# A change to a kernel

A Trainium2 kernel in Tile. Each change is traced through the code before it is run; then its result is given, and at the end why.

## The inputs

From the reference program:

~~~python
kernel_name = 'mk_xattn_ffn_d1_seqx_r4_fa3e8d'
~~~

The reference program's inputs, by name, type and shape:

~~~text
x: float32 [8, 256, 512]
fside_S2_0: float32 [256]
ctx_2048: float32 [8, 256, 512]
L0_xattn_k: float32 [32, 512]
L0_ffn_gate_w: float32 [8, 512]
L0_ffn_shared_wg: float32 [704, 512]
L0_ffn_shared_wu: float32 [704, 512]
L0_ffn_shared_wd: float32 [512, 704]
L0_ffn_exp_wg: float32 [8, 352, 512]
L0_ffn_exp_wu: float32 [8, 352, 512]
L0_ffn_exp_wd: float32 [8, 512, 352]
~~~

## The kernel

This version passes the check below. Parts that the changes do not touch are left out, as marked.

~~~python
from contextlib import ExitStack
import concourse.bass as bass
import concourse.tile as tile
from concourse import mybir
from concourse.masks import make_identity
from concourse._compat import with_exitstack
F32 = mybir.dt.float32
I32 = mybir.dt.int32
AF = mybir.ActivationFunctionType
ALU = mybir.AluOpType
AX = mybir.AxisListType
PE = mybir.EngineType.PE
P = 128
B, D, L = 8, 256, 512
NH = 8
H = D // NH
NT = 16
R = D // NT
NTOK = NT * P
NLB = L // P
NCHUNK = 4
TPC = NT // NCHUNK
TC = TPC * P
NEXP = 8
# ... lines 25 to 27 left out
NSF = 6
LAST = SFF % P
SEVEN = 3
HT = TC // 2
NGU = 2 * NLB * FF
NWD = len(F_TILES) * L
Q = 32
NQ = P // Q
# ... lines 36 to 38 left out
NPURE, NMIX, NCOND = 26, NEXP, 16
NSURE, NHALF = NPURE + NMIX, NMIX + NCOND
NBLK = NPURE + NHALF
HP = P // 2
SIN, SOUT = (0, 0, 1, 1), (0, 1, 1, 0)
BIN, BOUT = (1, 3, 0, 2), (0, 2, 1, 3)
# ... lines 45 to 49 left out
H9 = 10
# ... lines 51 to 55 left out
def tile_xattn_moe(
# ... lines 57 to 64 left out
    sgu: bass.AP,
# ... lines 66 to 69 left out
):
    nc = tc.nc
    V, G, A, T, S = nc.vector, nc.gpsimd, nc.scalar, nc.tensor, nc.sync
    ctx.enter_context(tc.manual_schedule())
    PS = bass.MemoryType.PSUM
    def pool(name, bufs=1, stack=ctx, **kw):
        return stack.enter_context(tc.tile_pool(name=name, bufs=bufs, **kw))
    shared_scope, conv_scope, ps_scope = ExitStack(), ExitStack(), ExitStack()
    const = pool("const")
    small = pool("small", 2)
# ... lines 80 to 86 left out
    def load_tile(t):
        if t < NT:
            x1[t] = cvp.tile([P, L], F32, tag="x1", name=f"x1_{t}")
            S.dma_start(out=x1[t], in_=xv[t])
            ctxT[t] = cvp.tile([P, NLB + 2, B, R], F32, tag="ctx", name=f"ctxT_{t}", bufs=CTXBUFS)
            S.dma_start(out=ctxT[t], in_=cT[t])
    def load_residual(t):
        if 0 <= t < NT:
            x2[t] = shp.tile([P, L], F32, tag="x2", name=f"x2_{t}", bufs=9)
            S.dma_start(out=x2[t], in_=x[t])
    def load_toeplitz(h):
        if h < H:
            tzs[h] = cvp.tile([P, NTZ], F32, tag="tz", name=f"tz_{h}", bufs=TZBUFS)
            S.dma_start(out=tzs[h], in_=toep[h])
# ... lines 101 to 106 left out
    A.activation(const.tile([P, 1], F32, name="table_first"), ones[:, :1], AF.Sqrt)
# ... lines 108 to 112 left out
    S.dma_start(out=skip_sb, in_=skip.partition_broadcast(P))
    gw_sb = const.tile([P, NLB, 32], F32, name="gw_sb")
    G.memset(gw_sb, 0.0)
    S.dma_start(out=gw_sb[:, :, :NEXP], in_=gwT.rearrange("(k p) e -> p k e", p=P))
# ... lines 117 to 133 left out
    def iota(name, n, step, mult, base=0, dtype=F32):
        t = const.tile([P, n], dtype, name=name)
        G.iota(
# ... lines 137 to 139 left out
            channel_multiplier=mult,
# ... lines 141 to 143 left out
    tokoff = iota("tokoff", NT, P, 1, base=-NTOK)
# ... lines 145 to 148 left out
    xv_d = [dram.tile([P, L], F32, name=f"xv_d{t}") for t in range(NT)]
# ... lines 150 to 154 left out
    S.dma_start(out=table.rearrange("(p c) f -> p (c f)", p=P), in_=zero[:, : 2 * NCOL])
    S.dma_start(out=xn_d[NTOK:, :], in_=zero)
    S.dma_start(out=out[NTOK:, :], in_=zero)
    entries = const.tile([P, NCHUNK, TPC, 2, 2], F32, name="entries")
    masks = []
    for n in range(2):
# ... lines 161 to 163 left out
        masks.append(const.tile([P, 2 * TPC + 1, NEXP], F32, name=f"mask{n}"))
        G.memset(masks[n], 0.0)
    wshd = shp.tile([P, NSF, L], F32, name="wshd")
    wst_d = [dram.tile([P, 14 * P], F32, name=f"wst_d{ft}") for ft in range(NSF - 1)]
    raw, ups = {}, {}
    def raw_load(ft):
        tag, n = ("hT", NSF * TC) if ft % 2 == 0 else ("tb", 4 * TC)
        whole = shp.tile([P, n], F32, tag=tag, name=f"raw_{ft}")
        raw[ft] = whole[:, : 14 * P]
        S.dma_start(out=raw[ft][:, : 8 * P], in_=sgu[:, ft * 8 * P : (ft + 1) * 8 * P])
    def raw_sums(ft):
        def q(n):
            return raw[ft][:, n * 2 * P : (n + 1) * 2 * P]
        G.tensor_tensor(q(4), q(2), q(3), ALU.add)
# ... lines 178 to 180 left out
    def raw_store(ft):
        S.dma_start(out=wst_d[ft], in_=raw.pop(ft))
    def load_up(n):
        if n >= NCHUNK * NSF:
            return
        c, ft = divmod(n, NSF)
        if c >= SEVEN and ft in (2, 3):
            if ft == 2:
                both = shp.tile([P, 2, 8, P], F32, tag="tb", name=f"wst_{c}")
                ups[n], ups[n + 1] = both[:, 0], both[:, 1]
            w = ups[n]
        else:
            w = ups[n] = shp.tile([P, 14, P], F32, tag="wst", name=f"wst_{c}_{ft}", bufs=2)
# ... lines 194 to 202 stand in the diff
        )
        for half in range(2):
            S.dma_start(
                out=wshd[half * LAST : (half + 1) * LAST, NSF - 1], in_=sd[(NSF - 1) * P :]
            )
    def stats(mv, n, src):
        st = small.tile([P, V.BN_STATS_DIM], F32, tag="st", name=f"st{n}")
        V.bn_stats(st, src)
        V.bn_aggr(mv, st)
    eps = const.tile([P, 1], F32, name="eps")
    G.memset(eps, EPS)
    def root(n, var, scale):
        r = small.tile([P, 1], F32, tag="rstd", name=f"rstd{n}", bufs=3)
        A.activation(r, var, AF.Sqrt, scale=scale, bias=eps)
        return r
    def sums_of(src, scratch, n):
        mean = small.tile([P, 1], F32, tag="mean", name=f"mean{n}")
        var = small.tile([P, 1], F32, tag="var", name=f"var{n}")
        A.activation(scratch, src, AF.Identity, accum_out=mean)
# ... lines 222 to 231 stand in the diff
        nb = small.tile([P, 1], F32, tag="nb", name=f"nb{n}", bufs=3)
        V.scalar_tensor_tensor(nb, mv[:, 0:1], -1.0, r, ALU.mult, ALU.mult)
        return r, nb
    def normed(xn, src, rb):
        A.activation(xn, src, AF.Identity, scale=rb[0], bias=rb[1])
    def transposed(dst, src, n):
        pt = ps_tp.tile([P, NLB, P], F32, tag="tp", name=f"pt{n}")
        for k in range(NLB):
            T.transpose(pt[:, k, :], src[:, k * P : (k + 1) * P], ident)
        A.copy(dst, pt)
    vT, convT, xfT, xn1, xn2 = {}, {}, {}, {}, {}
    def make_first_vT():
        vT[0] = cvp.tile([P, NLB, B, R], F32, tag="vT", name="vT_0")
        xn = xn1.pop(0)
# ... lines 246 to 249 left out
        first = BIN.index(0)
        for at in slice(first, first + 1), slice(0, first), slice(first + 1, NLB):
            A.copy(vT[0][:, at].rearrange("p k b r -> p k (b r)"), pt[:, at])
    def make_vT(t):
        vT[t] = cvp.tile([P, NLB, B, R], F32, tag="vT", name=f"vT_{t}")
        transposed(vT[t].rearrange("p k b r -> p k (b r)"), xn1.pop(t), f"v_{t}")
    xq = {}
    def quarters(key, rows_d):
        xq[key] = cvp.tile([P, NQ, P], F32, tag="xq", name=f"xq_{key[0]}{key[1]}", bufs=3)
        for q in range(NQ):
            S.dma_start(
                out=xq[key][q * Q : (q + 1) * Q],
                in_=rows_d[:, q * P : (q + 1) * P].rearrange("(c b) m -> b c m", b=Q),
            )
    def squares_T(dst, key):
        V.transpose(
            dst.rearrange("p k (c b) -> p c k b", b=Q),
            xq.pop(key).rearrange("p c (k a) -> p c k a", a=Q),
        )
    ahead = {}
    def first_sums(t):
        if t >= NT:
            return
        xn1[t] = cvp.tile([P, NQ, NLB, Q], F32, tag="xn1", name=f"xn1_{t}", bufs=2)
        ahead[t] = sums_of(x1[t], xn1[t].rearrange("p s k a -> p (s k a)"), f"1_{t}")
# ... lines 275 to 284 stand in the diff
    def square_vT(t):
        vT[t] = cvp.tile([P, NLB, B, R], F32, tag="vT", name=f"vT_{t}")
        squares_T(vT[t].rearrange("p k b r -> p k (b r)"), ("v", t))
    def second_norm(t, rb):
        xn = cvp.tile([P, L], F32, tag="xn2", name=f"xn2_{t}", bufs=2)
        normed(xn, x2[t], rb)
        A.dma_start(out=xn_d[t * P : (t + 1) * P, :], in_=xn)
        if t < NT - 1:
            return
        xn2[t] = cvp.tile([P, NLB, NQ, Q], F32, tag="xn1", name="xn2_kqa", bufs=2)
        A.copy(xn2[t], xn.rearrange("p (q k a) -> p k q a", q=NQ, a=Q))
    def xfT_of(t):
        c, i = divmod(t, TPC)
        if i == 0:
            xfT[c] = shp.tile([P, NLB, TPC, P], F32, tag="xfT", name=f"xfT_{c}", bufs=2)
        return xfT[c][:, :, i, :]
    def square_xfT(t):
        squares_T(xfT_of(t), ("f", t))
    def make_xfT(t):
        transposed(xfT_of(t), xn2.pop(t).rearrange("p k q a -> p (k q a)"), f"f_{t}")
# ... lines 305 to 308 left out
    def make_kv(h):
        if h >= H:
# ... lines 311 to 313 left out
        for mb in range(NLB):
            at = BIN.index(mb)
            G.tensor_tensor(
                kv[:, at],
                vT[t][:, at, :, cols].unsqueeze(2).to_broadcast([P, B, NH, NH]),
                ctxT[t][:, at, :, cols].unsqueeze(3).to_broadcast([P, B, NH, NH]),
                ALU.mult,
            )
        kvs[h] = kv
        if h >= H9:
            ks = rows.tile([P, L], F32, tag="xg", name=f"ks_{h}")
            flat = kv.rearrange("p k b j i -> p k (b j i)")
            G.tensor_tensor(ks, flat[:, BIN.index(0)], flat[:, BIN.index(1)], ALU.add)
            td = cvp.tile([P, 2, P], F32, tag="td", name=f"td_{h}", bufs=2)
# ... lines 328 to 334 stand in the diff
            ks, td = kss.pop(h)
            same = ps_tp.tile([P, L], F32, tag="tp", name=f"same_{h}")
        pss = {
            n: ps_acc.tile([P, 2, B, NH, NH], F32, tag="acc", name=f"cv_{h}_{n}")
            for n in ((1, 0) if nine else (0, 1))
        }
        places = [BOUT.index(lb) for lb in range(NLB)]
        banks = [pss[n // 2][:, n % 2].rearrange("p b j i -> p (b j i)") for n in places]
        half = slice(0, HP), slice(HP, P)
        whole = slice(0, P)
        others = [0, 1, 1, 2] if nine else [0, 1, 2, 3]
        total = [[n + 1 + (half_of != SOUT[lb]) for half_of in range(2)] for lb, n in enumerate(others)]
        left = [list(n) for n in total]
        def product(lb, w, x, cols=whole):
            here = [n for n in range(2) if cols.start <= n * HP < cols.stop]
            first = left[lb][here[0]] == total[lb][here[0]]
            for n in here:
                left[lb][n] -= 1
            return T.matmul(
                banks[lb][cols],
                lhsT=w,
                rhs=x,
                start=first,
                stop=all(left[lb][n] == 0 for n in here),
            )
        def of(at, n=2, rows=whole):
            return tz[rows, at * HP : (at + n) * HP]
        def diagonal():
            def corner(lb, same_in, same_out):
# ... lines 364 to 366 left out
                return product(lb, of(at, 1, half[n]), kv[half[n], BIN.index(lb)], cols)
            for lb in range(NLB):
                ins = corner(lb, False, False)
            for lb in range(NLB):
                corner(lb, True, True)
            tc.add_manual_dep(
                T.nop().ins,
                ins.ins.name,
                mybir.DependencyInfo(mybir.DependencyClass.Sync, mybir.DependencyReason.DATA),
                reason="two halves of the array add to one place of a bank",
# ... lines 377 to 381 left out
        elif not nine:
            order = [None, (0, 2), (1, 2), (0, 1), (0, 3), (1, 3), (2, 3)]
        else:
            order = [(0, 1), (2, 3)]
            T.matmul(same, lhsT=of(TZ_AT[0, 2]), rhs=ks, start=True, stop=True)
            again, turned = [
                rows.tile([P, L], F32, tag="xg", name=f"{name}_{h}") for name in ("same", "turned")
            ]
            for n in range(2):
                A.copy(turned[half[n]], same[half[1 - n]])
            A.copy(again, same)
            boths[h] = {2: again, 3: turned}
        for pair in order:
            if pair is None:
                diagonal()
            else:
                mb, lb = pair
                product(lb, of(TZ_AT[pair]), kv[:, BIN.index(mb)])
# ... lines 400 to 405 stand in the diff
        t, cols = head_cols(h)
        if t not in convT:
            convT[t] = cvp.tile([P, NLB, B, R], F32, tag="conv", name=f"convT_{t}", bufs=2)
        for i, lb in enumerate(BOUT[2 * n : 2 * n + 2]):
            if lb in boths.get(h, ()):
                bank = ps[:, i].rearrange("p b j i -> p (b j i)")
                V.tensor_tensor(bank, bank, boths[h].pop(lb), ALU.add)
        prod = cvp.tile([P, 2 * B, NH, NH], F32, tag="prod", name=f"prod_{h}_{n}", bufs=1)
        two = slice(2 * n, 2 * n + 2)
        V.tensor_tensor(
            prod,
            ps.rearrange("p k b j i -> p (k b) j i"),
            ctxT[t][:, 2 + 2 * n : 4 + 2 * n, :, cols]
            .rearrange("p k b i -> p (k b) i")
            .unsqueeze(2)
            .to_broadcast([P, 2 * B, NH, NH]),
            ALU.mult,
        )
        V.tensor_reduce(
            convT[t][:, two, :, cols].rearrange("p k b j -> p (k b) j"), prod, AX.X, ALU.add
        )
    skips, sums = {}, {}
    BY_HEAD = "p k b (h i) -> p (k b h) i"
    def skip_products(h):
        if h >= H:
# ... lines 431 to 434 left out
        G.tensor_tensor(
# ... lines 436 to 438 left out
            ALU.mult,
        )
    def skip_sum(t):
        if t >= NT:
            return
        n = 2 * B * 2
        sums[t] = small.tile([P, 3 * n], F32, tag="w", name=f"w_{t}")
        V.tensor_reduce(
            sums[t][:, : 2 * n], skips[t].rearrange(BY_HEAD, i=NH), AX.X, ALU.add
        )
    def skip_turn(t):
        if t >= NT:
            return
        n = 2 * B * 2
        for half in range(2):
            A.copy(
                sums[t][half * HP : (half + 1) * HP, 2 * n :],
                sums[t][(1 - half) * HP : (2 - half) * HP, :n],
            )
    def skip_spread(t):
        if t >= NT:
            return
        G.tensor_tensor(
            skips[t].rearrange(BY_HEAD, i=NH),
            ctxT[t][:, 2:].rearrange(BY_HEAD, i=NH),
            sums.pop(t)[:, 2 * B * 2 :].unsqueeze(2).to_broadcast([P, NLB * B * 2, NH]),
            ALU.mult,
        )
    def add_skip(t):
        V.tensor_tensor(convT[t], convT[t], skips.pop(t), ALU.add)
# ... lines 469 to 474 left out
    def residual_squares(t):
        rt = rows.tile([P, NQ, NLB, Q], F32, tag="xT", name=f"rt_{t}", bufs=3)
        V.transpose(
            rt,
            convT[t].rearrange("p k b r -> p k (b r)").rearrange("p k (j b) -> p j k b", b=Q),
        )
        S.dma_start(out=cv_d[t], in_=rt.rearrange("p j k a -> p (j k a)"))
        rd = rows.tile([P, NQ, NLB, Q], F32, tag="xT", name=f"rd_{t}", bufs=3)
        for j in range(NQ):
            S.dma_start(
# ... lines 485 to 488 left out
    def add_residual(t):
# ... lines 490 to 492 left out
        V.tensor_tensor(x2[t], x2[t], res.pop(t), ALU.add)
    def add_residual_T(t):
        ps = res.pop(t).rearrange("p k (i a) -> p k i a", a=Q)
        v = x2[t].rearrange("p (i k a) -> p k i a", i=NQ, a=Q)
        V.tensor_tensor(v, v, ps, ALU.add)
    lg, plT, picks = {}, {}, {}
    scatters = []
    def route_logits(c):
# ... lines 501 to 509 left out
        lg[c] = small.tile([P, TC], F32, tag="lg", name=f"lg_{c}")
        A.copy(lg[c], pl)
# ... lines 512 to 518 left out
    def route_scores(c):
        logit = small.tile(shape, F32, tag="logit", name=f"logit_{c}")
        V.tensor_reduce(
# ... lines 522 to 524 left out
            ALU.add,
        )
        A.activation(plT[c][:, :, :NEXP], logit, AF.Sigmoid)
    def route_pick(c):
        def rt(name, s=shape, dtype=F32):
            return small.tile(s, dtype, tag=name, name=f"{name}_{c}")
        ps = plT.pop(c)
# ... lines 532 to 534 left out
        best = rt("best", [P, TPC])
        top, sel = [], []
        for n in range(2):
            src = left if n else score
            top.append(rt(f"top{n}", [P, TPC]))
            sel.append(rt(f"sel{n}"))
            V.tensor_reduce(top[n], src, AX.X, ALU.max)
            V.tensor_tensor(key, src, along(top[n]), ALU.is_equal)
            V.tensor_tensor(key, key, rank.unsqueeze(1).to_broadcast(shape), ALU.mult)
            V.tensor_reduce(best, key, AX.X, ALU.max)
            V.tensor_tensor(sel[n], key, along(best), ALU.is_equal)
            if n == 0:
                V.scalar_tensor_tensor(left, sel[0], -2.0, score, ALU.mult, ALU.add)
        second, den = pt(3, 1)[:, :, 0], ps[:, :, 3 * 32 + 1]
        V.tensor_reduce(second, left, AX.X, ALU.max)
        V.tensor_tensor(den, top[0], second, ALU.add)
        V.tensor_scalar(den, den, 1e-20, 1.0 / SCALE, ALU.add, ALU.mult)
        V.reciprocal(den, den)
        entry = entries[:, c]
        for n in range(2):
            V.tensor_tensor(entry[:, :, n, 1], top[n], den, ALU.mult)
        mask = masks[c % 2]
        V.tensor_tensor(key, key, along(best), ALU.is_equal)
        V.tensor_tensor(mask[:, TPC : 2 * TPC], sel[0], key, ALU.add)
        picks[c] = (sel, entry, mask)
    ranks = {}
    def route_ranks(c):
        _, _, mask = picks[c]
        ps = ps_tp.tile([P, TPC + 1, NEXP], F32, tag="tp", name=f"rk_{c}")
# ... lines 564 to 572 left out
    def route_places(c):
        def rt(name, s=shape, dtype=F32):
            return small.tile(s, dtype, tag=name, name=f"{name}_{c}")
        sel, entry, _ = picks.pop(c)
        ps = ranks.pop(c)
        pos = ps[:, :TPC]
        V.tensor_tensor(pos, pos, place.unsqueeze(1).to_broadcast(shape), ALU.add)
        V.tensor_tensor(place, place, ps[:, TPC], ALU.add)
        for n in range(2):
            at, to = rt("at"), rt(f"to{n}", [P, TPC], I32)
            V.tensor_tensor(at, pos, sel[n], ALU.mult)
            with nc.allow_low_precision(reason="whole numbers below 2**14"):
                V.tensor_reduce(to, at, AX.X, ALU.add)
            for i in range(TPC):
                ins = G.indirect_dma_start(
                    out=table,
                    out_offset=bass.IndirectOffsetOnAxis(ap=to[:, i : i + 1], axis=0),
# ... lines 590 to 594 left out
                tc.declare_no_dep(ins.ins, group="table", reason="no two rows have one place")
                tc.add_to_no_dep_group("table", ins.ins)
                scatters.append(ins)
    hTs, tbs = {}, {}
    owed = []
    def token_sums(c, engine):
        tb = tbs[c] = shp.tile([P, 4, 2, HT], F32, tag="tb", name=f"tb_{c}")
        b11, b12, b21, b22 = [
            xfT[c][:, k : k + 2].rearrange("p k i t -> p k (i t)")[:, :, n : n + HT]
            for k in (0, 2)
            for n in (0, HT)
        ]
        t1, t2, t3, t4 = [tb[:, n] for n in range(4)]
        engine.tensor_tensor(t1, b12, b11, ALU.subtract)
# ... lines 609 to 615 stand in the diff
            hTs[c] = shp.tile([P, NSF, TC], F32, tag="hT", name=f"hT_{c}")
        pair = ps_acc.tile([P, 2, TC], F32, tag="acc", name=f"gu_{c}_{ft}")
        first, second = slice(0, HT), slice(HT, TC)
# ... lines 619 to 682 stand in the diff
        rhs = [xfT[c][:, k].rearrange("p i t -> p (i t)") for k in range(NLB)]
        pair = ps_acc.tile([P, 2, TC], F32, tag="acc", name=f"gu_{c}_{ft}")
        def product(n):
            ps = pair[:, n]
            for k in range(NLB):
                T.matmul(
                    ps, lhsT=w7[:, n * NLB + k], rhs=rhs[k], start=(k == 0), stop=(k == NLB - 1)
                )
            return ps
        if ft < NSF - 1:
            w = P
            g, u = product(0), product(1)
        else:
            w = LAST
            g = product(0)
            u = g[w:]
# ... lines 699 to 704 stand in the diff
                V.tensor_tensor(hTs[c][:, ft, :], sg, u, ALU.mult)
                return
            for half in range(2):
                V.tensor_tensor(
                    by_half(hTs[c][half * w : (half + 1) * w, ft], half),
                    by_half(sg[:w], half),
                    by_half(u, half),
                    ALU.mult,
                )
        owed.append(rest)
    def by_half(a, half):
        return a.rearrange("p (i h t) -> p i h t", h=2, t=P)[:, :, half]
# ... lines 717 to 724 stand in the diff
        ps = both[-1][:, i % 2]
        for ft in range(NSF - 1):
            T.matmul(
                ps,
                lhsT=hTs[c][:, ft, i * P : (i + 1) * P],
                rhs=wshd[:, ft, :],
                start=(ft == 0),
                stop=False,
            )
        pair.append((t, ps))
        if i % 2 == 0:
            return
        for half, (tt, pp) in enumerate(pair):
            at = slice(half * LAST, (half + 1) * LAST)
            j = tt - c * TPC
            T.matmul(
                pp,
                lhsT=hTs[c][at, NSF - 1, j * P : (j + 1) * P],
                rhs=wshd[at, NSF - 1, :],
# ... lines 744 to 746 left out
        ready = pair[:]
        pair.clear()
        def rest():
            for tt, pp in ready:
                V.tensor_tensor(x2[tt], pp, x2[tt], ALU.add)
                S.dma_start(out=out[tt * P : (tt + 1) * P, :], in_=x2[tt])
        owed.append(rest)
    def down_steps(c, i, n):
        for j in range(i, i + n):
            down_step(c, j)
    steps = []
    for c in range(NCHUNK):
# ... lines 759 to 767 stand in the diff
        V.tensor_tensor(place, place, base, ALU.subtract)
        counts = small.tile([P, TC], F32, tag="lg", name="counts")
        full = counts[:, : NEXP * CPE].rearrange("p (e i) -> p e i", i=CPE)
        V.tensor_tensor(
            full,
            place.unsqueeze(2).to_broadcast([P, NEXP, CPE]),
            thresh.unsqueeze(1).to_broadcast([P, NEXP, CPE]),
            ALU.is_gt,
        )
        nblk = g("nblk", [P, NEXP])
        V.tensor_reduce(nblk, full, AX.X, ALU.add)
        V.tensor_scalar_max(nblk, nblk, 1.0)
        ends = g("ends", [P, 2 * NEXP])
        V.tensor_copy(ends[:, 0:1], nblk[:, 0:1])
        for e in range(1, NEXP):
            V.tensor_tensor(ends[:, e : e + 1], ends[:, e - 1 : e], nblk[:, e : e + 1], ALU.add)
        gap = g("gap", [P, NEXP])
        V.tensor_scalar(gap, nblk, -1.0, float(CPE), ALU.mult, ALU.add)
# ... lines 786 to 795 left out
        with nc.allow_low_precision(reason="whole numbers below 8"):
            V.tensor_reduce(ek, past[:, :, : NEXP - 1], AX.X, ALU.add)
        V.tensor_tensor(past, past, gap.unsqueeze(1).to_broadcast(full_k), ALU.mult)
        col = g("col", [P, NPURE])
        V.tensor_reduce(col, past, AX.X, ALU.add)
        V.tensor_tensor(col, col, blockno, ALU.add)
# ... lines 802 to 804 left out
    def half_experts(nblk, ends):
        odd = g("odd", [P, NEXP])
        V.scalar_tensor_tensor(odd, nblk, -float(P), place, ALU.mult, ALU.add)
        V.tensor_scalar(odd, odd, float(HP), None, ALU.is_gt)
        V.tensor_scalar(ends[:, :NEXP], ends[:, :NEXP], 2.0, None, ALU.mult)
        V.tensor_scalar(nblk, nblk, 2.0, None, ALU.mult)
        begin = g("begin", [P, 1])
        V.tensor_scalar_max(begin, ends[:, NEXP - 1 : NEXP], 2.0 * NPURE)
        for e in range(NEXP):
            at = NEXP + e
            V.tensor_tensor(
                ends[:, at : at + 1],
                ends[:, at - 1 : at] if e else begin,
                odd[:, e : e + 1],
                ALU.add,
            )
        skip_by = g("skip_by", [P, 2 * NEXP])
        most = NEXP - 1
        V.tensor_scalar(skip_by[:, :NEXP], nblk, -1.0, float(HALVES), ALU.mult, ALU.add)
        V.tensor_tensor(skip_by[:, NEXP:-1], skip_by[:, :most], nblk[:, 1:], ALU.add)
        V.tensor_tensor(skip_by[:, NEXP:-1], skip_by[:, NEXP:-1], odd[:, :most], ALU.subtract)
        turn = skip_by[:, most:NEXP]
        V.tensor_scalar(turn, turn, nblk[:, 0:1], ends[:, most:NEXP], ALU.add, ALU.add)
        V.tensor_scalar(turn, turn, begin, -float(HALVES * NEXP), ALU.subtract, ALU.add)
        V.memset(skip_by[:, -1:], 4096.0)
        segs = [P, NHALF, 2 * NEXP]
        past = small.tile([P, TC], F32, tag="lg", name="past_half")[:, : NHALF * 2 * NEXP]
# ... lines 832 to 838 left out
        V.tensor_tensor(past, past, skip_by.unsqueeze(1).to_broadcast(segs), ALU.mult)
        half = g("half", [P, NHALF])
        V.tensor_reduce(half, past, AX.X, ALU.add)
        V.tensor_tensor(half, half, halfno, ALU.add)
# ... lines 843 to 850 left out
        with nc.allow_low_precision(reason="whole numbers below 8"):
            V.tensor_reduce(eh, past[:, :, : NEXP - 1], AX.X, ALU.add)
        any_half = g("any_half", [P, 2, NHALF])
        for n in range(2):
            V.tensor_scalar(any_half[:, n], half, float(-n), lane2, ALU.add, ALU.is_equal)
# ... lines 856 to 860 left out
    def load_table():
        tab = const.tile([P, P, 2], F32, name="tab")
        second, first = slice(HP, P), slice(0, HP)
        by_block = table.rearrange("(k b) f -> k b f", b=P)
        most = P - 16
        for p0, p1, to, k0, half in (
            (0, P, first, 0, second),
            (0, most, second, 1, first),
            (most, P - 1, second, most + 1, first),
            (P - 1, P, second, 0, first),
        ):
            ins = S.dma_start(out=tab[p0:p1, to], in_=by_block[k0 : k0 + p1 - p0, half])
            for s in scatters:
                tc.add_manual_dep(
                    ins.ins,
                    s.ins.name,
# ... lines 877 to 879 left out
                    reason="the table's rows come from all of them",
# ... lines 881 to 884 left out
    gate = g("gate", [P, NBLK])
    def lay_rows(to, ps, name, at=slice(0, P)):
        spare = g(name, [P, to.shape[1]])
        V.tensor_scalar(spare[at], ps, 0.0, lane[at], ALU.is_equal, ALU.mult)
        V.scalar_tensor_tensor(to, ps, float(NTOK), spare[at], ALU.add, ALU.add)
    def slots(tab, pick):
        ps = ps_tp.tile([P, 2, NPURE], F32, tag="tp", name="slots_ps")
# ... lines 892 to 894 left out
        V.tensor_copy(gate[:, :NPURE], ps[:, 1, :])
    def half_slots(any_half, first_half):
        ps = ps_tp.tile([P, 3, NHALF], F32, tag="tp", name="halves_ps")
# ... lines 898 to 907 left out
        for at, f, to in ((1, 0, 0), (1, 1, 1), (0, 0, 2)):
            T.matmul(
                ps[halves[at], to, :NMIX],
# ... lines 911 to 915 left out
        for n, m in enumerate((NHALF, NMIX)):
            at, cols = halves[n], slice(NPURE, NPURE + m)
            lay_rows(row[at, cols], ps[at, 0, :m], f"spare_{n}", at)
            V.tensor_copy(gate[at, cols], ps[at, 1, :m])
        lay_rows(second_row, ps[halves[0], 2, :NMIX], "spare_2", halves[0])
    def first_of_all(t):
        mv = small.tile([P, V.BN_AGGR_DIM], F32, tag="mv", name=f"mvp_{t}")
        stats(mv, f"p_{t}", x1[t])
        xn1[t] = cvp.tile([P, L], F32, tag="xn1", name=f"xn1_{t}", bufs=2)
        r = root(f"p_{t}", mv[:, 1:2], 1.0)
        V.reciprocal(r, r)
        V.tensor_scalar(xn1[t], x1.pop(t), mv[:, 0:1], r, ALU.subtract, ALU.mult)
    first_of_all(0)
    warm = ps_acc.tile([P, 2, L], F32, tag="acc", name="warm")[:, 0, : 2 * P]
    def fill(n):
        for _ in range(n):
# ... lines 932 to 934 left out
    fill(FILL)
    make_kv(0)
    first_of_all(1)
    make_kv(1)
    skip_products(0)
    skip_products(1)
    lane2 = iota("lane2", 1, 0, 2)
    blockno = iota("blockno", NPURE, 1, 0)
    halfno = iota("halfno", NHALF, 1, 0, base=2 * NPURE)
    thresh = iota("thresh", CPE, P, 0, base=P)
    expert_thresh = iota("expert_thresh", NEXP - 1, HALVES, 0, base=HALVES)
# ... lines 946 to 960 stand in the diff
    def step():
        nonlocal done
        _, f, *a = next(todo)
        f(*a)
        done += 1
    for h in range(H):
        t, odd = divmod(h, 2)
        load_toeplitz(h + 2)
        if not odd:
            load_tile(t + 3)
# ... lines 971 to 1008 stand in the diff
                residual_squares(t - 1)
            if t + 1 < NT:
                square_vT(t + 1)
            if t > 1 and not picks_here:
                square_xfT(t - 2)
        if picks_here:
            route_pick(c)
        if c >= 0 and r == 4:
            route_places(c)
# ... lines 1018 to 1028 stand in the diff
        if odd:
            skip_spread(t)
        make_kv(h + 2)
        skip_products(h + 2)
        for f, ft in raw_plan.get(h, ()):
            if f is not raw_load:
                f(ft)
        if r == 0 and 0 <= c < SEVEN:
# ... lines 1037 to 1047 stand in the diff
            if r == 1:
                route_T(c)
            if r == 3:
                route_ranks(c)
    last_t, last_c = NT - 1, NCHUNK - 1
    settle()
    add_skip(last_t)
    square_xfT(last_t - 1)
    step()
    residual_T(last_t)
    settle()
    add_residual(last_t)
    mv = small.tile([P, V.BN_AGGR_DIM], F32, tag="mv", name="mv_last")
    stats(mv, "2_last", x2[last_t])
    second_norm(last_t, rstd_of(mv, "_last"))
# ... lines 1063 to 1067 left out
    for e in range(NEXP):
        S.dma_start(out=wgu_sb[:, e], in_=egu[e])
    step()
    assert done == len(steps) - NSF - TPC - 1
    route_logits(last_c)
    settle()
# ... lines 1074 to 1077 left out
    settle()
# ... lines 1079 to 1084 left out
    settle()
    for n in range(4):
        step()
        settle()
# ... lines 1089 to 1091 left out
    settle()
# ... lines 1093 to 1095 left out
    def send_late():
        while late:
            send, *half = late.pop()
# ... lines 1099 to 1102 left out
    def gather(b):
        n = rows_in(b)
        own = rows if b < NSURE else spare
        picked = own.tile([P, L], F32, tag="picked", name=f"picked_{b}", bufs=2 if b < NSURE else 1)
# ... lines 1107 to 1115 left out
        S.dma_start(out=picked_d, in_=picked[:n])
        picked_ds[b] = picked_d
    def bring(b):
        n, picked_d = rows_in(b), picked_ds.pop(b)
        xgs[b] = (rows if b < NSURE else spare).tile([P, NQ, P], F32, tag="xg", name=f"xg_{b}")
        for q in range(NQ):
            S.dma_start(
# ... lines 1123 to 1125 left out
    def load_ek(b):
        i = b - NPURE
        e = nc.values_load(
            ek[0:1, b : b + 1] if i < 0 else eh[0:1, i : i + 1], engines=[PE], min_val=0,
            max_val=NEXP - 1 if i >= 0 else min(b, NEXP - 1),
            skip_runtime_bounds_check_because="an expert is a count of at most seven",
        )
        eks[b] = [(slice(0, P if i < 0 else HP), e)]
        if 0 <= i < NMIX:
            eks[b].append((slice(HP, P), i))
    def weights(sb, b, e, at, n):
        most = NEXP if b >= NPURE else min(b + 1, NEXP)
        w = sb[:, :most].rearrange("p e f -> p (e f)")
        at = e * sb.shape[2] + at
        return w[:, at : at + n] if isinstance(e, int) else w[:, bass.ds(at, n)]
    def block_T(b):
        own = (rows, 3) if b < NSURE else (spare, 1)
        nq = rows_in(b) // Q
        xTs[b] = own[0].tile([P, NLB, NQ, Q], F32, tag="xT", name=f"xT_{b}", bufs=own[1])
        V.transpose(
            xTs[b][:, :, :nq].rearrange("p k c b -> p c k b"),
            xgs.pop(b)[:, :nq].rearrange("p c (k a) -> p c k a", a=Q),
# ... lines 1148 to 1159 left out
    for k in range(TPC):
        step()
        settle()
# ... lines 1163 to 1168 left out
    def load_wd(e):
# ... lines 1170 to 1172 left out
        S.dma_start(
            out=wde[:, 0:2, :], in_=ed[e, 0 : 2 * P].rearrange("(t p) d -> p t d", p=P)
        )
        S.dma_start(out=wde[: FF - 2 * P, 2, :], in_=ed[e, 2 * P : FF])
# ... lines 1177 to 1185 left out
    def block_up(k, last):
        n = rows_in(k)
        ps = (ps_b if k < NSURE else ps_spare).tile([P, 2, L], F32, tag="up", name=f"up_{k}")
# ... lines 1189 to 1199 left out
        A.activation(hk[:n], ps[:n, 0, :FF], AF.Silu)
        xTs.pop(k)
        if not last:
            V.tensor_tensor(hk[:n], hk[:n], ps[:n, 1, :FF], ALU.mult)
            hs[k] = hk
            return
        hp = blk.tile([P, NF, NQ, Q], F32, tag="hp", name=f"hp_{k}", bufs=1)
        for q0, q1, n in ((0, NQ - 1, NF), (NQ - 1, NQ, NF - 1)):
            squares = slice(q0 * NF * Q, (q0 * NF + (q1 - q0) * n) * Q)
            V.tensor_tensor(
# ... lines 1210 to 1212 left out
                ALU.mult,
            )
        hs[k] = hp
    def last_hT(k):
        hp = hs.pop(k).rearrange("p t q a -> p (t q a)")
        pt = ps_y.tile([P, NF, P], F32, tag="dn", name=f"hT_ps_{k}")
        hT = blk.tile([P, NF, NQ, Q], F32, tag="hT", name=f"hTb_{k}")
        for ft, (f0, fw) in enumerate(F_TILES):
            T.transpose(pt[:fw, ft], hp[:, f0 : f0 + fw], ident)
        A.copy(hT[:, : NF - 1].rearrange("p t c b -> p t (c b)"), pt[:, : NF - 1])
        V.tensor_copy(hT[:fw, NF - 1].rearrange("p c b -> p (c b)"), pt[:fw, NF - 1])
        hTb[k] = hT
    def block_hT(k):
        hk = hs.pop(k)
# ... lines 1227 to 1237 left out
    def block_down(k):
        if k < NSURE:
            ps = ps_y.tile([P, L], F32, tag="dn", name=f"y_{k}")
        else:
            ps = ps_spare.tile([P, 2, L], F32, tag="up", name=f"y_{k}")[:, 0]
        hT = hTb.pop(k)
        for ft, (_, fw) in enumerate(F_TILES):
# ... lines 1245 to 1252 left out
        y = (blk if k < NSURE else spare).tile([P, L], F32, tag="y", name=f"ys_{k}", bufs=4 if k < NSURE else 1)
        n = rows_in(k)
        A.activation(y[:n], ps[:n], AF.Copy, scale=gate[:n, k : k + 1])
        def send(at, index, col):
            G.indirect_dma_start(
# ... lines 1258 to 1265 left out
                compute_op=ALU.add,
            )
        send(eks[k][0][0], row, k)
        if len(eks[k]) > 1:
            late.append((send, slice(HP, P), second_row, k - NPURE))
    more = nc.values_load(
        used[0:1, 0:1], min_val=2 * NPURE, max_val=2 * NPURE + NHALF,
        skip_runtime_bounds_check_because="the rows fill at most so many halves",
# ... lines 1274 to 1307 left out
def _orders():
    import numpy as np
    l = np.arange(L).reshape(NLB, 2, HP)
    ins = [l[mb, ::-1] if SIN[mb] else l[mb] for mb in BIN]
    outs = [l[lb, ::-1] if SOUT[lb] else l[lb] for lb in BOUT]
    ins, outs = [np.concatenate(o).reshape(L) for o in (ins, outs)]
    return ins, outs, outs.reshape(NLB, NQ, Q).transpose(1, 0, 2).reshape(L)
def _laid_out(a):
# ... lines 1316 to 1318 left out
    ins, outs, rows = _orders()
# ... lines 1320 to 1324 left out
    ins, outs = np.argsort(rows)[ins], np.argsort(rows)[outs]
    lag = np.arange(HP)[None, :] - np.arange(HP)[:, None]
    padded = np.concatenate([np.zeros((H, P), np.float32), a["L0_xattn_k"]], axis=1)
# ... lines 1328 to 1334 left out
    x = a["x"].reshape(B, NT, R, L).transpose(1, 0, 2, 3).reshape(NT, P, L)
    c = a["ctx_2048"].reshape(B, NT, R, L)
    c = np.concatenate([c[..., ins], c[..., outs[2 * P :]]], axis=-1).reshape(B, NT, R, NLB + 2, P)
# ... lines 1338 to 1343 left out
    sgu = np.concatenate([w.transpose(1, 0, 2).reshape(P, -1) for w in cols], axis=1)
# ... lines 1345 to 1349 left out
    return {
        "x": x,
        "xv": x[..., ins],
# ... lines 1353 to 1356 left out
        "sgu": sgu,
# ... lines 1358 to 1361 left out
def kernel(**inputs):
# ... lines 1363 to 1368 left out
    for name, a in given.items():
        a = _np.ascontiguousarray(a)
        arrays[f"in_{name}_dram"] = a
        args.append(
            nc.dram_tensor(
# ... lines 1374 to 1376 left out
    args.append(nc.dram_tensor("out_0_dram", (NTOK + P, L), F32, kind="ExternalOutput").ap())
# ... lines 1378 to 1380 left out
    o = r.results[0]["out_0_dram"][:NTOK, _np.argsort(_orders()[2])].reshape(NT, B, R, L)
    return _np.ascontiguousarray(o.transpose(1, 0, 2, 3)).reshape(B, D, L)
~~~

## The check

Each version is built for the chip and then run in the instruction-level simulator with its race detector on. The run must end, and the outputs must be finite and agree with the reference within bounds. A version can fail by a data race, a semaphore race, a deadlock, NaN or inf, wrong values, a read of memory that it has not written, or a refusal by the build. The simulator fills memory that was never written with NaN and refuses most reads of bytes that still belong to an earlier tile. Tile gives a tile its slot at its first write; tiles of one tag take their slots in the order in which the code first writes them, while other ready work may be reordered; a deadlock over slots is found when the kernel is built.

## Change 1, to the kernel above

~~~diff
--- before.py
+++ after.py
@@ -194,9 +194,11 @@
         flat = w.rearrange("p n m -> p (n m)")
         if ft == NSF - 1 or c >= SEVEN:
             m = (8 if ft < NSF - 1 else 4) * P
-            A.dma_start(out=flat[:, :m], in_=sgu[:, ft * 8 * P : ft * 8 * P + m])
+            (S if c < SEVEN else A).dma_start(
+                out=flat[:, :m], in_=sgu[:, ft * 8 * P : ft * 8 * P + m]
+            )
         else:
-            A.dma_start(out=flat, in_=wst_d[ft])
+            S.dma_start(out=flat, in_=wst_d[ft])
     def load_shared():
         S.dma_start(
             out=wshd[:, : NSF - 1], in_=sd[: (NSF - 1) * P].rearrange("(t p) d -> p t d", p=P)
@@ -222,10 +224,10 @@
         A.mul(mean, mean, -1.0 / L)
         A.activation(scratch, src, AF.Square, bias=mean, accum_out=var)
         return mean, var
-    def bias_of(n, mean, r):
+    def bias(n, mean, r, sign):
         nb = small.tile([P, 1], F32, tag="nb", name=f"nb{n}", bufs=3)
-        A.mul(nb, mean, r)
-        return r, nb
+        V.tensor_scalar(nb, mean, r, sign, ALU.mult, ALU.mult)
+        return nb
     def rstd_of(mv, n):
         r = root(n, mv[:, 1:2], 1.0)
         V.reciprocal(r, r)
@@ -275,10 +277,13 @@
     def first_root(t):
         mean, var = ahead[t]
         ahead[t] = mean, root(f"1_{t}", var, 1.0 / L)
-    def first_norm(t):
+    def first_bias(t):
         mean, r = ahead.pop(t)
         V.reciprocal(r, r)
-        rb = bias_of(f"1_{t}", mean, r)
+        rb = r, bias(f"1_{t}", mean, r, 1.0)
+        ahead[t] = rb
+    def first_norm(t):
+        rb = ahead.pop(t)
         xn = xn1.pop(t)
         normed(xn, x1.pop(t).rearrange("p (k s a) -> p s k a", s=NQ, a=Q), rb)
         A.dma_start(out=xv_d[t], in_=xn.rearrange("p s k a -> p (s k a)"))
@@ -328,7 +333,7 @@
             tb = tzs[h][:, : 4 * P].rearrange("p (n m q) -> p n m q", n=2, m=2)
             G.tensor_tensor(td, tb[:, :, 0], tb[:, :, 1], ALU.subtract)
             kss[h] = ks, td
-    def conv_products(h):
+    def conv_products(h, between=None):
         kv, tz = kvs.pop(h).rearrange("p k b j i -> p k (b j i)"), tzs.pop(h)
         nine = h >= H9
         if nine:
@@ -400,6 +405,8 @@
         if nine:
             product(3, td[:, 0], kv[:, BIN.index(0)])
             diagonal()
+            if between:
+                between()
             product(2, td[:, 1], kv[:, BIN.index(1)])
         return pss
     def weigh(h, n, ps):
@@ -609,7 +616,8 @@
         engine.tensor_tensor(t2, b22, t1, ALU.subtract)
         engine.tensor_tensor(t4, b21, t2, ALU.subtract)
         engine.tensor_tensor(t3, b22, b12, ALU.subtract)
-    def seven_step(c, ft):
+    begun = {}
+    def begin_seven(c, ft):
         n = c * NSF + ft
         w = ups.pop(n)
         if ft == 0:
@@ -619,64 +627,75 @@
         p11, p12, p21, p22 = [pair[:, n, at] for n in range(2) for at in (first, second)]
         g = shp.tile([P, TC], F32, tag="g", name=f"g_{c}_{ft}", bufs=2)
         u = hTs[c][:, ft, :]
+        tb = tbs[c]
         def rhs(k, at):
             return xfT[c][:, k : k + 2].rearrange("p k i t -> p k (i t)")[:, :, at]
-        tb = tbs[c]
-        copied, others = [], []
-        for i, (ps, a, b, copy) in enumerate((
-            (p22, 0, rhs(0, first), g[:, first]),
-            (p12, 4, tb[:, 0], u[:, second]),
-            (p22, 5, tb[:, 1], g[:, second]),
-            (p11, 1, rhs(2, first), None),
-            (p12, 6, rhs(2, second), None),
-            (p21, 3, tb[:, 3], None),
-            (p22, 2, tb[:, 2], u[:, first]),
-        )):
-            bank = ps is p11 or ps is p12
+        products, copied = {0: [], 1: []}, {0: [], 1: []}
+        def free_of(ins, others):
+            for other in others:
+                tc.declare_no_dep(ins.ins, other.ins, reason="it is of the other bank")
+        def product(bank, ps, a, x, start=False):
             for k in range(2):
                 ins = T.matmul(
                     ps,
                     lhsT=w[:, 2 * a + k],
-                    rhs=b[:, k],
-                    start=i < 2 and k == 0,
+                    rhs=x[:, k],
+                    start=start and k == 0,
                     stop=k == 1,
                     skip_group_check=True,
                 )
-                for other, c_ins in copied:
-                    if other is not bank:
-                        tc.declare_no_dep(ins.ins, c_ins.ins, reason="the copy reads the other bank")
-                if i > 4:
-                    others.append(ins)
-            if i == 3:
-                load_up(n + 1)
-                if n == SEVEN * NSF - 1:
-                    load_up(n + 3)
-                    load_up(n + 4)
-            if copy is not None:
-                copied.append((bank, A.copy(copy, ps)))
-            if i == 6:
-                others.append(copied[-1][1])
-        def rest():
+                free_of(ins, copied[1 - bank])
+                products[bank].append(ins)
+        def copy(bank, to, ps):
+            ins = A.copy(to, ps)
+            free_of(ins, products[1 - bank])
+            copied[bank].append(ins)
+        def front():
+            product(1, p22, 0, rhs(0, first), True)
+            product(0, p12, 4, tb[:, 0], True)
+        def front_copies():
+            copy(1, g[:, first], p22)
+            copy(0, u[:, second], p12)
+        def back():
+            product(1, p22, 5, tb[:, 1])
+            copy(1, g[:, second], p22)
+            product(0, p11, 1, rhs(2, first))
+            product(0, p12, 6, rhs(2, second))
+            product(1, p21, 3, tb[:, 3])
+            product(1, p22, 2, tb[:, 2])
+            copy(1, u[:, first], p22)
+        def gate():
+            load_next(n)
             ins = V.tensor_tensor(pair[:, 0], pair[:, 0], g, ALU.add)
-            for i in others:
-                tc.declare_no_dep(ins.ins, i.ins, reason="it is of the other bank")
+            free_of(ins, products[1] + copied[1][-1:])
             silu = A.activation(g, pair[:, 0], AF.Silu)
-            ins = V.tensor_tensor(pair[:, 1], pair[:, 1], u, ALU.add)
-            tc.declare_no_dep(ins.ins, silu.ins, reason="it reads the other bank")
-            V.tensor_tensor(u, pair[:, 1], g, ALU.mult)
-        owed.append(rest)
+            def up():
+                ins = V.tensor_tensor(pair[:, 1], pair[:, 1], u, ALU.add)
+                free_of(ins, [silu])
+                V.tensor_tensor(u, pair[:, 1], g, ALU.mult)
+            return up
+        return front, front_copies, back, gate
+    def is_seven(c, ft):
+        return c < SEVEN and ft < NSF - 1
+    def seven_step(c, ft):
+        if (c, ft) not in begun:
+            begun[c, ft] = begin_seven(c, ft)
+            begun[c, ft][0]()
+            begun[c, ft][1]()
+        _, _, back, gate = begun.pop((c, ft))
+        back()
+        owed.append(gate)
+    def load_next(n):
+        most = SEVEN * NSF - 1
+        for m in {most: (n + 2, n + 3, n + 4), most + 1: (n + 4,), most + 2: (n + 4,)}.get(
+            n, (n + 2,) if n < most else ()
+        ):
+            load_up(m)
     def up_step(c, ft):
-        if c < SEVEN and ft < NSF - 1:
+        if is_seven(c, ft):
             seven_step(c, ft)
             return
         n = c * NSF + ft
-        if c < SEVEN:
-            load_up(n + 1)
-            if n == SEVEN * NSF - 1:
-                load_up(n + 3)
-                load_up(n + 4)
-        elif ft in (1, 2):
-            load_up(n + 3)
         w7 = ups.pop(n)
         if ft == 0:
             hTs[c] = shp.tile([P, NSF, TC], F32, tag="hT", name=f"hT_{c}")
@@ -699,6 +718,7 @@
         sg = shp.tile([P, TC], F32, tag="g", name=f"sg_{c}_{ft}", bufs=2)
         A.activation(sg[:w], g[:w], AF.Silu if c < SEVEN else AF.Sigmoid)
         def rest():
+            load_next(n)
             if c >= SEVEN:
                 V.tensor_tensor(sg[:w], sg[:w], g[:w], ALU.mult)
             if ft < NSF - 1:
@@ -717,8 +737,6 @@
     pair, both = [], []
     def down_step(c, i):
         settle()
-        if c == SEVEN - 1 and i == 0:
-            load_up(SEVEN * NSF + 1)
         t = c * TPC + i
         if i % 2 == 0:
             both.append(ps_acc.tile([P, 2, L], F32, tag="acc", name=f"dn_{t}"))
@@ -759,9 +777,13 @@
         steps += [(8 * c + 11, up_step, c, ft) for ft in range(NSF)]
         n = 2 if c < NCHUNK - 2 else 1
         steps += [(8 * c + 11, down_steps, c, i, n) for i in range(0, TPC, n)]
+    def settle_first():
+        later = [f() for f in owed]
+        owed.clear()
+        return [f for f in later if f]
     def settle():
-        while owed:
-            owed.pop(0)()
+        for f in settle_first():
+            f()
     def g(name, s, dtype=F32):
         return const.tile(s, dtype, name=name)
     def block_experts():
@@ -946,15 +968,15 @@
     first_block = iota("first_block", NEXP, CPE, 0, base=-1)
     G.memset(first_block[:, 0:1], float(P - 1))
     raw_plan = {
-        2: [(raw_load, 0)],
-        3: [(raw_load, 1), (raw_sums, 0)],
-        4: [(raw_store, 0), (raw_sums, 1)],
-        5: [(raw_store, 1), (raw_load, 2)],
-        6: [(raw_load, 3), (raw_sums, 2)],
-        7: [(raw_store, 2), (raw_sums, 3)],
-        8: [(raw_store, 3), (raw_load, 4)],
-        9: [(raw_sums, 4)],
-        10: [(raw_store, 4)],
+        1: [(raw_load, 0)],
+        2: [(raw_load, 1), (raw_sums, 0)],
+        3: [(raw_store, 0), (raw_sums, 1)],
+        4: [(raw_store, 1), (raw_load, 2)],
+        5: [(raw_load, 3), (raw_sums, 2)],
+        6: [(raw_store, 2), (raw_sums, 3)],
+        7: [(raw_store, 3), (raw_load, 4)],
+        8: [(raw_sums, 4)],
+        9: [(raw_store, 4)],
     }
     todo = iter(steps)
     done = 0
@@ -971,38 +993,77 @@
             load_residual(t - 1)
         elif t == NT - 1:
             load_residual(t)
-        if h == 9:
+        if h == 13:
             load_shared()
         for f, ft in raw_plan.get(h, ()):
             if f is raw_load:
                 f(ft)
         c, r = divmod(h - 10, 8)
-        settle()
-        if c >= 0 and r == 2:
+        nine, picks_here = h >= H9, c >= 0 and r == 2
+        ready = done < h - 10 + h // (H - 1) and steps[done][0] <= h
+        between = copies = None
+        if ready and steps[done][1] is up_step and is_seven(*steps[done][2:]):
+            def between(at=steps[done][2:]):
+                begun[at] = begin_seven(*at)
+                begun[at][0]()
+            def copies(at=steps[done][2:]):
+                begun[at][1]()
+        later = settle_first()
+        if picks_here:
             route_scores(c)
-        if odd and t + 2 < NT:
-            first_root(t + 2)
-        pss = conv_products(h)
-        if odd:
-            skip_turn(t)
-        if not odd:
-            first_sums(t + 2)
-        elif t + 2 < NT:
-            first_norm(t + 2)
-            quarters(("v", t + 2), xv_d[t + 2])
-        nine, picks_here = h >= H9, c >= 0 and r == 2
-        if not nine:
-            weigh(h, 0, pss[0])
-        if odd and t > 0:
+        def second_stats():
             add_residual(t - 1)
             mv = small.tile([P, V.BN_AGGR_DIM], F32, tag="mv", name=f"mv_{h}")
             stats(mv, f"2_{t}", x2[t - 1])
-            rt = root(f"2_{t}", mv[:, 1:2], 1.0)
-            V.reciprocal(rt, rt)
-            nb = small.tile([P, 1], F32, tag="nb", name=f"nb2_{t}", bufs=3)
-            V.tensor_scalar(nb, mv[:, 0:1], rt, -1.0, ALU.mult, ALU.mult)
-            second_norm(t - 1, (rt, nb))
+            return mv
+        def second_bias(mv, r):
+            V.reciprocal(r, r)
+            return r, bias(f"2_{t}", mv[:, 0:1], r, -1.0)
+        def put_second(rb):
+            second_norm(t - 1, rb)
             quarters(("f", t - 1), xn_d[(t - 1) * P : t * P, :])
+        def put_first():
+            first_norm(t + 2)
+            quarters(("v", t + 2), xv_d[t + 2])
+        ahead_too = t + 2 < NT
+        if not odd:
+            for f in later:
+                f()
+            pss = conv_products(h, between)
+            first_sums(t + 2)
+            if copies:
+                copies()
+        elif nine:
+            mv = second_stats()
+            if ahead_too:
+                first_root(t + 2)
+            r2 = root(f"2_{t}", mv[:, 1:2], 1.0)
+            for f in later:
+                f()
+            if ahead_too:
+                first_bias(t + 2)
+            rb2 = second_bias(mv, r2)
+            pss = conv_products(h, between)
+            if ahead_too:
+                put_first()
+            if copies:
+                copies()
+            put_second(rb2)
+            if r == 3:
+                square_xfT(t - 2)
+            skip_sum(t)
+            skip_turn(t)
+        else:
+            first_root(t + 2)
+            pss = conv_products(h)
+            skip_turn(t)
+            first_bias(t + 2)
+            put_first()
+        if not nine:
+            weigh(h, 0, pss[0])
+        if odd and t > 0 and not nine:
+            mv = second_stats()
+            put_second(second_bias(mv, root(f"2_{t}", mv[:, 1:2], 1.0)))
         if not odd and t > 0:
             add_skip(t - 1)
             if t - 1 in SQUARES:
@@ -1018,11 +1079,9 @@
         if nine:
             weigh(h, 1, pss[1])
             weigh(h, 0, pss[0])
-            if picks_here:
-                square_xfT(t - 2)
         else:
             weigh(h, 1, pss[1])
-        if not odd:
+        if not odd and not nine:
             skip_sum(t)
         if h == 0:
             make_vT(1)
@@ -1037,11 +1096,13 @@
             token_sums(c, G)
         if h == 10:
             load_up(0)
+            load_up(1)
         if c >= 0 and r == 1:
             route_logits(c)
-        while done < h - 10 + h // (H - 1) and steps[done][0] <= h:
+        while ready:
             settle()
             step()
+            ready = done < h - 10 + h // (H - 1) and steps[done][0] <= h
         if not odd and t > 0 and t - 1 not in SQUARES:
             residual_T(t - 1)
         if c >= 0:
~~~

### Trace

1. The diff hunk by hunk.
 - `load_up`: weight DMAs for `c < SEVEN` move from the A queue to S (tag `wst`, 2 slots).
 - `bias` replaces `bias_of`: the product moves from A to V.tensor_scalar (tag `nb`).
 - `first_norm` is split into `first_bias` and `first_norm`, handed over through `ahead`.
 - `conv_products` gets a `between` hook ahead of its last product.
 - `seven_step` becomes `begin_seven` with front, front_copies, back and gate. PSUM tag `acc`, tiles `g`, `hT`, `tb`, and new no-dep declarations.
 - `load_next` replaces the scattered `load_up` calls.
 - `settle` gains `settle_first`.
 - `raw_plan` moves one head earlier; `load_shared` moves from head 9 to 13.
 - The head loop is reordered: `second_stats`, `put_first`, `put_second`, `square_xfT`, `skip_sum`.

2. Is the new bias right? `sums_of` leaves `mean` multiplied by -1/L, so `V.tensor_scalar(nb, mean, r, sign, ...)` with sign 1.0 gives -mean*r. The second norm passes positive `mv[:, 0:1]` with -1.0. Operands are [P,1] SBUF fp32 starting at partition 0; a pointer scalar with an immediate is a form the Trainium skill describes for the Vector engine. `ahead[t]` holds (mean, var), then (mean, r), then (r, nb); `first_norm` pops the last. At h=1: `first_root(2)`, `first_bias(2)`, `put_first`, with `first_sums(2)` from h=0. The names are written before they are read.

3. Raw plan slots. raw_0 (`hT`) loads at h=1, sums at 2, stores at 3; raw_2 loads at 4. raw_1 (`tb`) loads at 2, stores at 4; raw_3 loads at 5. raw_2 stores at 6; raw_4 loads at 7, stores at 9. Every load follows the store that empties its slot, even with one slot. `load_up(0)` at h=10 then reads `wst_d[0]`, a tracked DRAM tile stored at h=3.

4. Are weights present when popped? `load_up(0)` and `load_up(1)` run at h=10; the gate of n loads n+2, emitted after `back()` of n, so the old slot's matmuls precede it. First trip: n=0 begins at h=11, its gate at h=12 loads 2, and n=2 begins at h=13. Middle: n=5 is stepped at h=16 and its `rest` loads 7; 6 came from gate 4. End: most=17 loads 19, 20, 21; 16 loaded 18; 18 loads 22; 19 loads 23. The `wst` order is 16, 17, 18, 19, 22, 23, so 22 reuses 18's slot and 23 reuses 19's, each after its matmuls. 20 and 21 share one `tb` tile, whose predecessor was last read by n=16. No pop meets a missing key, and no slot waits on later code.

5. Step counting. Chunks 0 and 1 have 6+2 steps; chunks 2 and 3 have 6+4. At h=11 done=0 is below 1; at h=19 done=8 is chunk 1 ft 0 with threshold 19; at h=27 done=16 is chunk 2 ft 0. At h=31 the limit is 22, so ft 4 and ft 5 both go. `ready` is computed at the top and `done` does not move before `while ready`, so the begun key equals the stepped one. For ft 4 then ft 5 at h=31, `settle()` emits gate and up before ft 5.

6. Does the front deadlock on `acc`? In the nine order, (0,1), (2,3) and product(3) write pss[1], `diagonal` first writes pss[0], then `between` first writes the gu pair. Three pairs are live at once. The former loop stepped gu after both `weigh` calls and settled it before the next conv, so it needed only two. The `ps_acc` slot count is in left-out lines. Three pairs are 6 of the 8 PSUM banks, leaving two for `tp`, so it can fit; the printed lines do not decide it. With three slots: cv1(h+1) follows `weigh(h,1)`, cv0(h+1) follows `weigh(h,0)`, and gu(h+1) follows gate and up of gu(h), which both branches emit before `conv_products`. Down pairs are settled by `settle_first` too, since their `rest` returns None and is filtered. This stays the main uncertainty.

7. Values in the split products. p22 and p12 each get start at k=0 only, one per bank; p11 and p21 are written without start onto cleared bits, so they overwrite, as the Trainium skill says of a matmul without `first_mm`. The order of products and copies in `front`, `front_copies` and `back` keeps each snapshot: g first after a=0, u second after a=4, g second after a=5, u first after all of p22. `free_of(ins, copied[1 - bank])` leaves the same-bank copies as dependencies, so the second p22 product waits for the g-first copy.

8. Do the no-dep lines cut a real edge? Copies are freed from products of the other bank only; they write g or u, which no matmul touches. The gate's add writes bank 0 and reads g; it is freed from products[1] and from `copied[1][-1:]`, the u-first copy. The two g copies are not in that list. `up` is freed from the silu only, which reads bank 0 and writes g; the later multiply reading g keeps its edge. The banks differ, so the Trainium skill's collision rule does not apply.

9. Could an interposed front disturb the conv accumulation in pss[0]? It writes other banks, and zero regions are per bank; product(2) then continues lb 2 with its bits set. The `T.nop` between the row halves lies inside `diagonal`, untouched.

10. Moved `square_xfT`: at picks heads h=12, 20, 28 it is skipped, then at r==3 (h=13, 21, 29) run with the same t-2: 4, 8, 12. Tile 5 comes at h=14, so chunk order holds. `route_logits(0)` at h=11 needs tiles 0 to 3, the last at h=10. For `xq` (3 slots) at h=13: f(4) is still live, v(8) and f(5) enter; f(5) takes v(7)'s slot, consumed at h=12. Three live, three slots.

11. Moved `skip_sum`: h=8 sums t=4 and h=9 turns it; from h=11 the odd head sums, turns and then spreads. `skips[t]` is finished at head 2t-1, earlier than both. `second_stats` before conv uses a `res` made in the even head, which frees its tile sooner. `g` and `hT` reuse follows `up` and the down steps. `load_shared` at 13 precedes the first down at h=17.

12. Weighing: no value, order or slot fault follows from the printed lines. The riskiest access is the front's first write to a third `acc` pair inside `conv_products`; the `for f in later: f()` before each conv releases its predecessor, provided the pool has three slots. The forecast is a pass, with a slot deadlock as the leading alternative.

Verdict before the run: it passes the check (chance of passing: 82 in 100).

### Result

The version passed the check. It also gave the right result on a Trainium2 chip.

## Why change 1 passed

A near version failed with a data race:

~~~text
RaceCondition: Single-core race (core 0)
READ(g_0_0_1032) without proper synchronization with prior op WRITE(g_0_0_1032) which is Activation instruction #80, but this READ is only synchronized with Activation instructions through #74.
Prior Instruction I-1087 : ACT TensorCopy wait:S[PE_49]>=260 out=[dt.float32@g_0_0_1032_set+256:[[512, 128], [1, 256]]] in=[dt.float32@gu_0_0_1031_set+768:[[1024, 128], [1, 256]]]  update:S[Activation_49]++1
[cut]
~~~

From that version to this one:

~~~diff
--- before.py
+++ after.py
@@ -668,5 +668,5 @@
             load_next(n)
             ins = V.tensor_tensor(pair[:, 0], pair[:, 0], g, ALU.add)
-            free_of(ins, products[1] + copied[1])
+            free_of(ins, products[1] + copied[1][-1:])
             silu = A.activation(g, pair[:, 0], AF.Silu)
             def up():
~~~

The easiest place to break is the gate's first add, `V.tensor_tensor(pair[:, 0], pair[:, 0], g, ALU.add)`. It shares no bank with the bank-1 products, so dependencies are dropped by hand. But `copied[1]` holds three copies: into `g[:, first]`, into `g[:, second]` and into `u[:, first]`. The first two write the `g` that the add reads. Only the third touches nothing of the add's. `copied[1][-1:]` names just that one, so both true read-after-write edges stay.

The near version passed all of `copied[1]` to `free_of`. Its message gives the prior write as an ACT TensorCopy with output `g_0_0_1032_set+256` and input `gu_0_0_1031_set+768`. With TC 512 and HT 256 that is `copy(1, g[:, second], p22)`: p22 starts at 512 + 256. The read is synchronized only through Activation instruction #74, while the copy is #80. The part of the message shown does not print the reading instruction, but the one line that differs changes only the edges of this add, which reads `g`.

The code and the message give the rule: `declare_no_dep` removes a pair's own edge whatever bytes they share, so a different PSUM bank is no excuse when an SBUF tile is shared. The kernel before the change had the same limit: of the copies, `others` received only `copied[-1][1]`, at `i == 6`.

The trace in hindsight. The forecast was right, and step 8 decided it: it saw that the add "writes bank 0 and reads g" and that "The two g copies are not in that list". On recount one clause of step 8 is too broad: it says that no matmul touches `g` or `u`, but `u` is a slice of `hTs[c]`, which the matmuls of `down_step` read. None of the products that the copies are freed from reads it, so the conclusion holds. 

Step 6 rested on the unprinted slot count of `ps_acc`. The pass shows that the build found no slot deadlock with the front's pair first written inside `conv_products`; the number of slots remains unprinted. Step 11 leaned on left-out lines for where `res` is made. Step 12 called the third `acc` pair the riskiest access, while the near version shows that the narrower danger lay in the list of step 8.

To carry over. When a change lists instructions for `declare_no_dep` because they use another PSUM bank, compare every operand of each pair, the SBUF tiles included, and keep out any instruction that writes bytes the other reads or writes.
